# A change to a kernel

A Trainium2 kernel in raw Bass. Each change is traced through the code before it is run; then its result is given, and at the end why.

## The inputs

From the reference program:

~~~python
kernel_name = 'mk_adj_ffn_d1_adj_r2_1599d5'
~~~

The reference program's inputs, by name, type and shape:

~~~text
x: float32 [8, 1024, 128]
adj: float32 [8, 1024, 1024]
L0_gnn_epsilon: float32 []
L0_gnn_W1: float32 [128, 512]
L0_gnn_b1: float32 [512]
L0_gnn_rms_weight: float32 [512]
L0_gnn_W2: float32 [512, 128]
L0_gnn_b2: float32 [128]
L0_ffn_Wg: float32 [8, 128]
L0_ffn_bg: float32 [8]
L0_ffn_W1: float32 [8, 512, 128]
L0_ffn_b1: float32 [8, 512]
L0_ffn_W2: float32 [8, 128, 512]
L0_ffn_b2: float32 [8, 128]
~~~

## The kernel

This version passes the check below. Parts that the changes do not touch are left out, as marked.

~~~python
from contextlib import ExitStack
import numpy as np
import concourse.bass as bass
from concourse import mybir
FP32 = mybir.dt.float32
BF16 = mybir.dt.bfloat16
I32 = mybir.dt.int32
ALU = mybir.AluOpType
ACT = mybir.ActivationFunctionType
AX = mybir.AxisListType
P = 128
def build(nc, x, adj, eps, W1, b1, rms_w, W2, b2, Wg, bg, F1, fb1, F2, fb2, out):
    B, N, D = x.shape
    H = W1.shape[1]
    E = Wg.shape[0]
    TOK = B * N
    NT = TOK // P
    TPB = N // P
    GT = 4
    GTOK = GT * P
    NG = NT // GT
    GPB = TPB // GT
    assert GPB == 2
    HC = H // P
    TILE = 256
    J = TILE // P
    NTILE = (2 * TOK + E * (TILE - 1)) // TILE
    MAXT = TOK // TILE
    R = TOK + TILE
    SPARE = NTILE - 2 * TOK // TILE
    ROW = D + 1
    NOWHERE = 1.0e6
    CW1, CB1, CW2, CB2 = 0, H, H + HC, H + HC + H
    WROW = CB2 + D
    BIG = 3.0e38
    slots = nc.dram_tensor("slots", [E * R + SPARE * TILE, ROW], FP32, kind="Internal").ap()
    pairs_out = nc.dram_tensor("pairs_out", [2 * TOK, D], FP32, kind="Internal").ap()
    ctx = ExitStack()
    with ctx:
        def sb(name, shape, dt=FP32):
            return ctx.enter_context(nc.sbuf_tensor(name, shape, dt))
        def sem(name):
            return ctx.enter_context(nc.semaphore(name))
        x_all = sb("x_all", [P, NT, D])
        adj_in = [sb(f"adj_in{i}", [P, GT, N]) for i in range(2)]
        adjT = sb("adjT", [P, 4, GTOK])
        xn = sb("xn", [P, TPB, D])
        aggT = [sb(f"aggT{i}", [P, GTOK]) for i in range(2)]
        hb = sb("hb", [P, GT, H])
        hn = sb("hn", [P, GT, H])
        siluT = sb("siluT", [P, HC, GTOK])
        rows = [sb(f"rows{i}", [P, 2, GT, ROW]) for i in range(2)]
        xn2T = sb("xn2T", [P, GTOK])
        weights = sb("weights", [P, E, WROW])
# ... lines 55 to 57 left out
        b2s = sb("b2s", [P, D])
        bgs = sb("bgs", [P, E])
        epss = sb("epss", [P, 1])
        NS = HC + E * HC + E
        small = sb("small", [NS, D])
        smallT = sb("smallT", [P, NS])
        rmsT, fb1T, WgT = smallT[:, 0:HC], smallT[:, HC:HC + E * HC], smallT[:, HC + E * HC:NS]
        ident = sb("ident", [P, P])
# ... lines 66 to 72 left out
        place_id = sb("place_id", [P, 2, NT])
        pad_rows = sb("pad_rows", [P, J, ROW])
        ss = sb("ss", [P, GT])
        rms_var = sb("rms_var", [P, GT])
        rms_rstd = sb("rms_rstd", [P, GT])
        st1 = sb("st1", [P, TPB, 6])
        mv1 = sb("mv1", [P, TPB, 2])
        ve1 = sb("ve1", [P, TPB])
        rstd1 = sb("rstd1", [P, TPB])
        st2 = sb("st2", [P, GT, 6])
        mv2 = sb("mv2", [P, GT, 2])
        ve2 = sb("ve2", [P, GT])
        rstd2 = sb("rstd2", [P, GT])
# ... lines 86 to 96 left out
        dest = [sb(f"dest{i}", [P, 2, GT], I32) for i in range(2)]
# ... lines 98 to 124 left out
        def bank(name):
            return ctx.enter_context(nc.psum_tensor(name, [P, 512], FP32))
# ... lines 127 to 129 left out
        ps_y = bank("ps_y")
        ps_x = bank("ps_x")
        ps_g = bank("ps_g")
        s_x0 = sem("x0_in")
        s_xr = sem("x_rest_in")
        s_adj = [sem(f"adj_in_sem{i}") for i in range(2)]
        s_const = sem("const_in")
        s_F1 = sem("F1_in")
        s_F2 = sem("F2_in")
        s_fb2 = sem("fb2_in")
        s_ident = sem("ident_ready")
        s_made = sem("constants_made")
        s_smallT = sem("small_transposed")
        s_smallc = sem("small_copied")
        s_epsid = sem("eps_ident_ready")
        s_epsadd = sem("eps_added")
# ... lines 146 to 152 left out
        s_hb = sem("hb_ready")
        s_ss = sem("squares_summed")
        s_rms = sem("rms_rstd_ready")
        s_hn = sem("hn_ready")
        s_hT = sem("hn_transposed")
# ... lines 158 to 160 left out
        s_xb = sem("x_plus_b2_ready")
# ... lines 162 to 164 left out
        s_rs2 = sem("ln2_rstd_ready")
        s_row1 = sem("rows_first_ready")
        s_row2 = sem("rows_second_ready")
        s_xT = sem("xn2_transposed")
        s_xTc = sem("xn2T_ready")
        s_gate = sem("gate_done")
        s_both = sem("choices_ready")
        s_rank = sem("ranks_done")
        s_base = sem("base_updated")
        s_dest = sem("dest_ready")
        s_scat = [sem(f"rows_scattered{i}") for i in range(2)]
        s_dve = sem("dve_order")
        s_act = sem("act_order")
        s_pool = sem("pool_order")
        s_turn = sem("pool_turns")
        s_spare = sem("spare_rows_filled")
        s_tails = sem("tails_filled")
        s_table = sem("table_ready")
        s_wT = sem("weights_transposed")
        s_wTa = sem("weights_copied_act")
        s_wTd = sem("weights_copied_dve")
        s_fb1c = sem("fb1_copied")
        s_slot = [sem(f"slot_in{i}") for i in range(4)]
        s_wcur = [sem(f"wcur_in{i}") for i in range(4)]
# ... lines 189 to 205 left out
        def wait(eng, s, v):
            if not (isinstance(v, int) and v <= 0):
                eng.wait_ge(s, v)
        class Order:
            def __init__(self, eng, s, links):
                self.eng, self.s, self.links, self.base, self.k = eng, s, links, 0, 0
            def step(self, base):
                self.base, self.k = base, 0
            def link(self, ins):
                self.k += 1
                ins.then_inc(self.s, 1)
                self.eng.wait_ge(self.s, self.base + self.k)
            def end(self):
                assert self.k <= self.links, self.k
                if self.k < self.links:
                    self.eng.sem_inc(self.s, self.links - self.k)
        def first_part(eng, step, last):
            def peeled(g):
                step(g, g % 2, g // 2)
            for g in range(4):
                peeled(g)
            with eng.Fori(2, B - 1) as b:
                for par in range(2):
                    step(b * 2 + par, par, b)
            for g in range(NG - 2, last + 1):
                peeled(g)
        def has(g, lag):
            return not isinstance(g, int) or 0 <= g - lag < NG
        LOOPED = (NTILE - 4) // 4
        def second_part(eng, step, lag):
            for t in range(4):
                step(t, t)
            with eng.Fori(1, 1 + LOOPED) as i:
                for k in range(4):
                    step(i * 4 + k, k)
            for t in range(4 + 4 * LOOPED, NTILE + lag):
                step(t, t % 4)
        def live(t, lag):
            return not isinstance(t, int) or 0 <= t - lag < NTILE
        def turn(t, k, n):
            return (t - k % n) // n if isinstance(t, int) else None
        block = ctx.enter_context(nc.Block())
        @block.sync
        def _(sp):
            sp.dma_start(x_all[:, 0:TPB, :], x_t[:, 0:TPB, :]).then_inc(s_x0, 16)
            sp.dma_start(adj_in[0][:, :, :], adj_g[0]).then_inc(s_adj[0], 16)
            sp.dma_start(adj_in[1][:, :, :], adj_g[1]).then_inc(s_adj[1], 16)
            sp.dma_start(x_all[:, TPB:NT, :], x_t[:, TPB:NT, :]).then_inc(s_xr, 16)
            with sp.Fori(1, B) as b:
                for par in range(2):
                    sp.wait_ge(s_tp, b * (2 * TPB) + (par - 1) * TPB)
                    sp.dma_start(adj_in[par][:, :, :],
                                 adj_g[bass.ds(b * 2 + par, 1)].rearrange("o p t m -> (o p) t m")
                                 ).then_inc(s_adj[par], 16)
            sp.wait_ge(s_tp, TPB * (NG - 1))
            sp.dma_start(F1raw, F1.rearrange("e (c p) d -> p (e c) d", p=P)).then_inc(s_F1, 16)
            sp.wait_ge(s_tp, TPB * NG)
            sp.dma_start(F2raw, F2.rearrange("e d h -> d e h")).then_inc(s_F2, 16)
            sp.wait_ge(s_table, 1)
            for e in range(E):
                row = sp.value_load(tail[0:1, e:e + 1], min_val=e * R, max_val=e * R + TOK)
                sp.dma_start(slots[bass.ds(row, TILE), :].rearrange("(p j) c -> p j c", j=J),
                             pad_rows[:, :, :]).then_inc(s_tails, 16)
            sp.wait_ge(s_tails, 16 * E)
            sp.wait_ge(s_spare, 16 * SPARE)
            sp.wait_ge(s_scat[0], 16 * GT * NG)
            sp.wait_ge(s_scat[1], 16 * GT * NG)
            sp.wait_ge(s_wTa, E)
            sp.wait_ge(s_wTd, E)
            sp.wait_ge(s_fb1c, 1)
            sp.wait_ge(s_fb2, 16)
            def load(t, k):
                expert = sp.value_load(table[0:1, 0, bass.ds(t, 1)], min_val=0, max_val=E - 1)
                first = sp.value_load(table[0:1, 1, bass.ds(t, 1)], min_val=0,
                                      max_val=E * R + (SPARE - 1) * TILE)
                wait(sp, s_eT, t - 3)
                wait(sp, s_goes, t - 3)
                sp.dma_start(slot[k][:, :, :], slots[bass.ds(first, TILE), :]
                             .rearrange("(p j) c -> p j c", j=J)).then_inc(s_slot[k], 16)
                wait(sp, s_l2, t - 3)
                wait(sp, s_ye, t - 3)
                sp.dma_start(wcur[k],
                             weights[:, bass.ds(expert, 1), :].rearrange("p o w -> p (o w)")
                             ).then_inc(s_wcur[k], 16)
            second_part(sp, load, 0)
            for b in range(B):
                if b == 0:
                    for k in range(4):
                        n = (NTILE + 3 - k) // 4
                        sp.wait_ge(s_ysc[k], 16 * J * n)
                if b >= 2:
                    sp.wait_ge(s_out, b - 1)
                for c in range(2):
                    sp.dma_start(Yin[b % 2][:, c, :, :], y_t[:, c, b * TPB:(b + 1) * TPB, :]).then_inc(s_yin[b % 2], 16)
        @block.tensor
        def _(pe):
            pe.wait_ge(s_const, 16 * 10)
            pe.wait_ge(s_ident, 1)
            pe.transpose(ps_g[:, 0:NS], small[:, :], ident[0:NS, 0:NS]).then_inc(s_smallT, 1)
            def step(g, par, b):
                def T(m):
                    if m == 0:
                        pe.wait_ge(s_epsadd, 4 * g + 4)
                    wait(pe, s_evD if m % 2 else s_evA, 4 * g + m // 2)
                    for j in range(GT):
                        ins = pe.transpose(ps_t[m % 2][:, j * P:(j + 1) * P],
                                           adj_in[par][:, j, m * P:(m + 1) * P], ident[:, :])
                    ins.then_inc(s_tp, 1)
                def M(m):
                    if m == 0:
                        if par == 0:
                            pe.wait_ge(s_xn, b + 1)
                        wait(pe, s_agg, g)
                    pe.wait_ge(s_evD if m % 2 else s_evA, 4 * g + m // 2 + 1)
                    pe.matmul(ps_agg[:, :], xn[:, m, :], adjT[:, m % 4, :],
                              start=(m == 0), stop=(m == TPB - 1)).then_inc(s_mm, 1)
                def tm(m):
                    if has(g, 0):
                        T(m)
                        if m >= 1:
                            M(m - 1)
                tm(0)
                tm(1)
                tm(2)
                if has(g, 2):
                    q = g - 2
                    pe.wait_ge(s_row1, q + 1)
                    for j in range(GT):
                        ins = pe.transpose(ps_x[:, j * P:(j + 1) * P], rows[par][:, 0, j, 0:D], ident[:, :])
                    ins.then_inc(s_xT, 1)
                if has(g, 1):
                    q = g - 1
                    pe.wait_ge(s_agg, q + 1)
                    for j in range(GT):
                        if j < 2:
                            wait(pe, s_silu, 4 * q - 1 + j)
                        else:
                            pe.wait_ge(s_hb, 4 * q + j - 1)
                        pe.matmul(ps_h[j % 2][:, :], aggT[1 - par][:, j * P:(j + 1) * P], W1s[:, :],
                                  start=True, stop=True).then_inc(s_h, 1)
                tm(3)
                if has(g, 2):
                    q = g - 2
                    pe.wait_ge(s_xTc, q + 1)
                    if isinstance(q, int) and q == 0:
                        pe.wait_ge(s_smallc, 1)
                    wait(pe, s_base, q)
                    for j in range(GT):
                        ins = pe.matmul(ps_g[:, j * E:(j + 1) * E], xn2T[:, j * P:(j + 1) * P], WgT,
                                        start=True, stop=True)
                    ins.then_inc(s_gate, 1)
                tm(4)
                tm(5)
                if has(g, 1):
                    q = g - 1
                    pe.wait_ge(s_hn, q + 1)
                    for c in range(HC):
                        if c >= 2:
                            pe.wait_ge(s_silu, 4 * q + c - 1)
                        for j in range(GT):
                            ins = pe.transpose(ps_h[c % 2][:, j * P:(j + 1) * P],
                                               hn[:, j, c * P:(c + 1) * P], ident[:, :])
                        ins.then_inc(s_hT, 1)
                tm(6)
                if has(g, 2):
                    q = g - 2
# ... lines 372 to 379 left out
                    ins.then_inc(s_rank, 1)
                tm(7)
                if has(g, 1):
                    q = g - 1
                    pe.wait_ge(s_silu, 4 * q + 4)
                    wait(pe, s_x1, q)
                    for j in range(GT):
                        for c in range(HC):
                            ins = pe.matmul(ps_y[:, j * P:(j + 1) * P], siluT[:, c, j * P:(j + 1) * P],
                                            W2s[:, c, :], start=(c == 0), stop=(c == HC - 1))
                    ins.then_inc(s_y, 1)
                if has(g, 0):
                    M(TPB - 1)
            first_part(pe, step, NG + 1)
            pe.wait_ge(s_F1, 16)
            pe.wait_ge(s_F2, 16)
            for e in range(E):
                if e == 0:
                    pe.wait_ge(s_evA, 4 * NG)
                    pe.wait_ge(s_evD, 4 * NG)
                wait(pe, s_wTa, e)
                for c in range(HC):
                    ins = pe.transpose(ps_t[0][:, c * P:(c + 1) * P], F1raw[:, e * HC + c, :], ident[:, :])
                ins.then_inc(s_wT, 1)
                wait(pe, s_wTd, e)
                for c in range(HC):
                    ins = pe.transpose(ps_t[1][:, c * P:(c + 1) * P], F2raw[:, e, c * P:(c + 1) * P], ident[:, :])
                ins.then_inc(s_wT, 1)
# ... lines 408 to 410 left out
            def tile(t, k):
                if live(t, 0):
                    pe.wait_ge(s_slot[k], 16 * (t // 4 + 1) if isinstance(t, int) else t * 4 + (16 - 4 * k))
                    wait(pe, s_eTc, t - 1)
                    for j in range(J):
                        ins = pe.transpose(ps_e[k % 2][:, j * P:(j + 1) * P], slot[k][:, j, 0:D], ident[:, :])
                    ins.then_inc(s_eT, 1)
                if live(t, 1):
# ... lines 419 to 422 left out
                    for c in range(HC):
                        wait(pe, s_reluD if c % 2 else s_reluA, 2 * (u - 1) + c // 2 + 1)
                        pe.matmul(ps_1[c][:, 0:TILE], wcur[ku][:, CW1 + c * P:CW1 + (c + 1) * P],
                                  xeT[ku % 2][:, :], start=True, stop=True).then_inc(s_l1, 1)
                if live(t, 2):
                    u, ku = t - 2, (k - 2) % 4
# ... lines 429 to 431 left out
                    for j in range(J):
                        for c in range(HC):
                            ins = pe.matmul(ps_2[ku % 2][:, j * P:(j + 1) * P], hT[ku % 2][:, c, j * P:(j + 1) * P],
                                            wcur[ku][:, CW2 + c * D:CW2 + (c + 1) * D],
                                            start=(c == 0), stop=(c == HC - 1))
                    ins.then_inc(s_l2, 1)
            second_part(pe, tile, 2)
        @block.scalar
        def _(act):
            act.dma_start(small[0:HC, :], rms_w.rearrange("(c p) -> c p", p=P)).then_inc(s_const, 16)
            act.dma_start(small[HC:HC + E * HC, :], fb1.rearrange("e (c p) -> (e c) p", p=P)).then_inc(s_const, 16)
            act.dma_start(small[HC + E * HC:NS, :], Wg[:, :]).then_inc(s_const, 16)
            act.dma_start(epss[:, :], eps.to_broadcast([P, 1])).then_inc(s_const, 16)
            act.dma_start(W1s[:, :], W1[:, :]).then_inc(s_const, 16)
            act.dma_start(b1s[:, :], b1[None, :].to_broadcast([P, H])).then_inc(s_const, 16)
            act.dma_start(b2s[:, :], b2[None, :].to_broadcast([P, D])).then_inc(s_const, 16)
            act.dma_start(bgs[:, :], bg[None, :].to_broadcast([P, E])).then_inc(s_const, 16)
            act.dma_start(W2s[:, 0:2, :], W2[0:H // 2, :].rearrange("(c p) d -> p c d", p=P)).then_inc(s_const, 16)
            act.dma_start(W2s[:, 2:4, :], W2[H // 2:H, :].rearrange("(c p) d -> p c d", p=P)).then_inc(s_const, 16)
            act.dma_start(weights[:, :, CB2:CB2 + D], fb2[None, :, :].to_broadcast([P, E, D])).then_inc(s_fb2, 16)
            def step(g, par, b):
                def evac(m):
                    if has(g, 0):
                        act.wait_ge(s_tp, TPB * g + m + 1)
                        wait(act, s_mm, TPB * g + m - 3)
                        act.activation(adjT[:, m % 4, :], ps_t[m % 2][:, :], ACT.Copy).then_inc(s_evA, 1)
                evac(0)
                evac(2)
                if has(g, 2):
                    q = g - 2
                    act.wait_ge(s_xT, q + 1)
                    wait(act, s_gate, q)
                    act.activation(xn2T[:, :], ps_x[:, :], ACT.Copy).then_inc(s_xTc, 1)
                    act.wait_ge(s_row1, q + 1)
                    act.activation(rows[par][:, 1, :, 0:D], rows[par][:, 0, :, 0:D], ACT.Copy).then_inc(s_row2, 1)
                if has(g, 1):
                    q = g - 1
                    wait(act, s_rms, q)
                    wait(act, s_hT, 4 * q)
                    for j in range(GT):
                        act.wait_ge(s_hb, 4 * q + j + 1)
                        act.activation(hn[:, j, :], hb[:, j, :], ACT.Square,
                                       accum_out=ss[:, j:j + 1]).then_inc(s_ss, 1)
                evac(4)
                if has(g, 1):
                    q = g - 1
                    wait(act, s_y, q)
                    for c in range(HC):
                        act.wait_ge(s_hT, 4 * q + c + 1)
                        act.activation(siluT[:, c, :], ps_h[c % 2][:, :], ACT.Silu,
                                       scale=rmsT[:, c:c + 1]).then_inc(s_silu, 1)
                evac(6)
            act.wait_ge(s_smallc, 1)
            act.activation(weights[:, :, CB1:CB1 + HC], fb1T.rearrange("p (e c) -> p e c", c=HC),
                           ACT.Copy).then_inc(s_fb1c, 1)
            first_part(act, step, NG + 1)
            for e in range(E):
                act.wait_ge(s_wT, 2 * e + 1)
                act.activation(weights[:, e, CW1:CW1 + H], ps_t[0][:, :], ACT.Copy).then_inc(s_wTa, 1)
            ps_1 = [ps_agg, ps_h[0], ps_h[1], ps_x]
            def tile(t, k):
                if live(t, 1):
                    u, ku = t - 1, (k - 1) % 4
                    for c in (0, 2):
                        act.wait_ge(s_l1, 4 * u + c + 1)
                        wait(act, s_l2, u - 1)
                        act.activation(hT[ku % 2][:, c, :], ps_1[c][:, 0:TILE], ACT.Relu,
                                       bias=wcur[ku][:, CB1 + c:CB1 + c + 1]).then_inc(s_reluA, 1)
            second_part(act, tile, 1)
            act.wait_ge(s_base, NG)
            act.activation(prob[:, 1, :], gap[:, :], ACT.Exp).then_inc(s_exp, 1)
            for b in range(B):
                act.wait_ge(s_out, b + 1)
                act.dma_start(out_t[:, b * TPB:(b + 1) * TPB, :],
                              x_all[:, b * TPB:(b + 1) * TPB, :]).then_inc(s_stored, 16)
            act.wait_ge(s_stored, 16 * B)
        @block.gpsimd
        def _(pool):
# ... lines 510 to 522 left out
            pool.iota(place_id[:, :, :], [[TOK, 2], [P, NT]], base=0, channel_multiplier=1,
                      allow_small_or_imprecise_dtypes=True)
            pool.iota(falling[:, :, :], [[0, GT], [-1, E]], base=E, channel_multiplier=0,
                      allow_small_or_imprecise_dtypes=True)
            pool.iota(base0[:, :], [[R, E]], base=0, channel_multiplier=0, allow_small_or_imprecise_dtypes=True)
            pool.iota(step_k[:, :, :], [[0, E], [TILE, MAXT]], base=0, channel_multiplier=0,
                      allow_small_or_imprecise_dtypes=True)
            pool.iota(t_idx[:, :, :], [[1, NTILE], [0, E]], base=0, channel_multiplier=0,
                      allow_small_or_imprecise_dtypes=True)
            pool.iota(upto[:, :, :], [[1, E], [-1, E]], base=0, channel_multiplier=0,
                      allow_small_or_imprecise_dtypes=True)
            order.link(pool.memset(pad_rows[:, :, D:D + 1], NOWHERE))
            pool.memset(both_pad := both[:, GT:GT + 1, :], 0.0).then_inc(s_made, 1)
            pool.wait_ge(s_const, 16 * 10)
            order.link(pool.tensor_scalar(eps_ident[:, :], ident[:, :], epss[:, 0:1], 1.0, ALU.mult, ALU.mult))
            for n in range(SPARE):
                r = E * R + n * TILE
                pool.dma_start(slots[r:r + TILE, :].rearrange("(p j) c -> p j c", j=J),
                               pad_rows[:, :, :]).then_inc(s_spare, 16)
            def inv_sqrt(square_, eps_, scratch, result, n, s_done):
                order.link(pool.tensor_tensor(scratch, square_, eps_[:, 0:n], ALU.add))
                pool.tensor_tensor(result, scratch, minus_half[:, 0:n], ALU.pow).then_inc(s_done, 1)
            def add_eps(g, par, b):
                pool.wait_ge(s_adj[par], 16 * b + 16)
                for j in range(GT):
                    col = (par * GT + j) * P
                    pool.tensor_tensor(adj_in[par][:, j, col:col + P], adj_in[par][:, j, col:col + P],
                                       eps_ident[:, :], ALU.add).then_inc(s_epsadd, 1)
            def x_plus_b2(b):
                xv = x_all[:, bass.ds(b * TPB, TPB), :] if not isinstance(b, int) else x_all[:, b * TPB:(b + 1) * TPB, :]
                pool.tensor_tensor(xv, xv, b2s[:, None, :].broadcast_to([P, TPB, D]), ALU.add).then_inc(s_xb, 1)
            pool.wait_ge(s_mv1, 1)
            inv_sqrt(mv1[:, :, 1], ln_eps, ve1[:, :], rstd1[:, :], TPB, s_rs1)
            add_eps(0, 0, 0)
            order.end()
            def step(g, par, b):
                order.step((g + 1) * 4)
                if has(g, 3):
                    pool.wait_ge(s_dest, g - 2)
                    pool.wait_ge(s_row2, g - 2)
                if has(g, 1):
                    q = g - 1
                    pool.wait_ge(s_ss, 4 * q + 4)
                    wait(pool, s_hn, q)
                    inv_sqrt(ss[:, :], rms_eps, rms_var[:, :], rms_rstd[:, :], GT, s_rms)
                if has(g, -1):
                    add_eps(g + 1, 1 - par, b + par)
                if par == 0 and has(g, 0):
                    pool.wait_ge(s_xn, b + 1)
                    pool.sem_inc(s_turn, 1)
                    x_plus_b2(b)
                if has(g, 3):
                    for c in range(2):
                        for j in range(GT):
                            pool.indirect_dma_start(
                                out=slots, out_offset=bass.IndirectOffsetOnAxis(ap=dest[1 - par][:, c, j:j + 1], axis=0),
                                in_=rows[1 - par][:, c, j, :], in_offset=None,
                                bounds_check=E * R - 1, oob_is_err=True).then_inc(s_scat[1 - par], 16)
                if par == 1 and has(g, -1):
                    pool.wait_ge(s_mv1, b + 2)
                    inv_sqrt(mv1[:, :, 1], ln_eps, ve1[:, :], rstd1[:, :], TPB, s_rs1)
                if has(g, 1):
                    q = g - 1
                    pool.wait_ge(s_mv2, q + 1)
                    wait(pool, s_row1, q)
                    inv_sqrt(mv2[:, :, 1], ln_eps, ve2[:, :], rstd2[:, :], GT, s_rs2)
                order.end()
            first_part(pool, step, NG + 2)
            def scatter(t, k):
                if live(t, 2):
                    u, ku = t - 2, (k - 2) % 4
                    pool.wait_ge(s_ye, u + 1)
                    pool.sem_inc(s_turn, 1)
                    for j in range(J):
                        pool.indirect_dma_start(
                            out=pairs_out, out_offset=bass.IndirectOffsetOnAxis(ap=goes[ku][:, j:j + 1], axis=0),
                            in_=ye[ku][:, j, :], in_offset=None,
                            bounds_check=2 * TOK - 1, oob_is_err=False).then_inc(s_ysc[ku], 16)
            second_part(pool, scatter, 2)
        @block.vector
        def _(dve):
            order = Order(dve, s_dve, 21)
            order.step(0)
            def ln1_stats(b):
                for j in range(TPB):
                    t = b * TPB + j
                    src = x_all[:, t, :] if isinstance(b, int) else x_all[:, bass.ds(t, 1), :].rearrange("p o d -> p (o d)")
                    ins = dve.bn_stats(st1[:, j, :], src)
                order.link(ins)
                wait(dve, s_rs1, b)
            def ln1_aggregate(b):
                for j in range(TPB):
                    ins = dve.bn_aggr(mv1[:, j, :], st1[:, j, :])
                ins.then_inc(s_mv1, 1)
            def ln1_norm(b):
                dve.wait_ge(s_rs1, b + 1)
                for j in range(TPB):
                    t = b * TPB + j
                    src = x_all[:, t, :] if isinstance(b, int) else x_all[:, bass.ds(t, 1), :].rearrange("p o d -> p (o d)")
                    ins = dve.tensor_scalar(xn[:, j, :], src, mv1[:, j, 0:1], rstd1[:, j:j + 1],
                                            ALU.subtract, ALU.mult)
                ins.then_inc(s_xn, 1)
            dve.wait_ge(s_x0, 16)
            ln1_stats(0)
            ln1_aggregate(0)
            dve.wait_ge(s_made, 1)
            dve.tensor_copy(base[:, :], base0[:, :])
            dve.tensor_scalar(upto[:, :, :], upto[:, :, :], 0.0, None, ALU.is_ge)
            dve.wait_ge(s_smallT, 1)
            dve.tensor_copy(smallT[:, :], ps_g[:, 0:NS]).then_inc(s_smallc, 1)
            ln1_norm(0)
            order.end()
            def step(g, par, b):
                order.step((g + 1) * 21)
                def evac(m):
                    if has(g, 0):
                        dve.wait_ge(s_tp, TPB * g + m + 1)
                        wait(dve, s_mm, TPB * g + m - 3)
                        dve.tensor_copy(adjT[:, m % 4, :], ps_t[m % 2][:, :]).then_inc(s_evD, 1)
                evac(1)
                if has(g, 1):
                    q = g - 1
                    for j in range(GT):
                        dve.wait_ge(s_h, 4 * q + j + 1)
                        dve.tensor_tensor(hb[:, j, :], ps_h[j % 2][:, :], b1s[:, :], ALU.add).then_inc(s_hb, 1)
                evac(3)
                if has(g, 1):
# ... lines 650 to 652 left out
                    for j in range(GT):
                        ins = dve.tensor_scalar(hn[:, j, :], hb[:, j, :], rms_rstd[:, j:j + 1], float(H) ** 0.5,
                                                ALU.mult, ALU.mult)
                    ins.then_inc(s_hn, 1)
                evac(5)
                if has(g, 2):
                    q = g - 2
                    dve.wait_ge(s_gate, q + 1)
                    order.link(dve.tensor_tensor(score[:, :, :], ps_g[:, 0:GT * E].rearrange("p (t e) -> p t e", e=E),
                                                 bgs[:, None, :].broadcast_to([P, GT, E]), ALU.add))
# ... lines 663 to 685 left out
                if has(g, 2):
                    q = g - 2
                    dve.wait_ge(s_rank, q + 1)
                    order.link(dve.tensor_tensor(place[:, :, :], ps_g[:, 0:GT * E].rearrange("p (t e) -> p t e", e=E),
                                                 base[:, None, :].broadcast_to([P, GT, E]), ALU.add))
                    dve.tensor_tensor(base[:, :], base[:, :], ps_g[:, GT * E:(GT + 1) * E], ALU.add).then_inc(s_base, 1)
                    order.link(dve.tensor_tensor(picked[:, :, :, :], onehot[:, :, :, :],
                                                 place[:, None, :, :].broadcast_to([P, 2, GT, E]), ALU.mult))
                    wait(dve, s_scat[par], (q // 2) * 128 if isinstance(q, int) else (q - par) * 64)
                    with nc.allow_low_precision(reason="sums of whole numbers below 2**24, one of them not zero"):
                        dve.tensor_reduce(dest[par][:, :, :].rearrange("p c t -> p (c t)"),
# ... lines 697 to 709 left out
                if has(g, 0):
                    dve.wait_ge(s_mm, TPB * g + TPB)
                    wait(dve, s_h, 4 * (g - 1))
                    dve.tensor_copy(aggT[par][:, :], ps_agg[:, :]).then_inc(s_agg, 1)
                if par == 1 and has(g, -1):
                    ln1_norm(b + 1)
                if has(g, 1):
                    q = g - 1
                    def tok(j):
                        t = q * GT + j
                        return x_all[:, t, :] if isinstance(q, int) else x_all[:, bass.ds(t, 1), :].rearrange("p o d -> p (o d)")
                    for j in range(GT):
                        ins = dve.bn_stats(st2[:, j, :], tok(j))
                    order.link(ins)
                    wait(dve, s_scat[1 - par], (q // 2) * 128 if isinstance(q, int) else (q - (1 - par)) * 64)
                    pv = place_id[:, :, q * GT:(q + 1) * GT] if isinstance(q, int) else place_id[:, :, bass.ds(q * GT, GT)]
                    dve.tensor_copy(rows[1 - par][:, :, :, D], pv)
                    for j in range(GT):
                        ins = dve.bn_aggr(mv2[:, j, :], st2[:, j, :])
                    ins.then_inc(s_mv2, 1)
                    dve.wait_ge(s_rs2, q + 1)
                    for j in range(GT):
                        ins = dve.tensor_scalar(rows[1 - par][:, 0, j, 0:D], tok(j), mv2[:, j, 0:1], rstd2[:, j:j + 1],
                                                ALU.subtract, ALU.mult)
                    ins.then_inc(s_row1, 1)
                order.end()
            first_part(dve, step, NG + 1)
            order.step((NG + 3) * 21)
            dve.wait_ge(s_base, NG)
            dve.tensor_copy(tail[:, :], base[0:1, :])
            order.link(dve.tensor_tensor(t_cnt[:, :], base[0:1, :], base0[0:1, :], ALU.subtract))
            order.link(dve.tensor_tensor(t_gt[:, :, :], t_cnt[:, :, None].broadcast_to([1, E, MAXT]), step_k[:, :, :], ALU.is_gt))
            order.link(dve.tensor_reduce(t_nt[:, :], t_gt[:, :, :], AX.X, ALU.add))
            order.link(dve.tensor_tensor(t_m[:, :, :], t_nt[:, None, :].broadcast_to([1, E, E]), upto[:, :, :], ALU.mult))
            order.link(dve.tensor_reduce(t_end[:, :], t_m[:, :, :], AX.X, ALU.add))
            order.link(dve.tensor_tensor(t_ge[:, :, :], t_idx[:, :, :], t_end[:, None, :].broadcast_to([1, NTILE, E]), ALU.is_ge))
            order.link(dve.tensor_tensor(t_gn[:, :, :], t_ge[:, :, :], t_nt[:, None, :].broadcast_to([1, NTILE, E]), ALU.mult))
            dve.tensor_reduce(t_e[:, :], t_ge[:, :, :], AX.X, ALU.add)
# ... lines 748 to 750 left out
            dve.scalar_tensor_tensor(table[:, 1, :], t_e[:, :], float(R), t_o[:, :], ALU.mult, ALU.add)
            dve.tensor_scalar(table[:, 0, :], t_e[:, :], float(E - 1), None, ALU.min).then_inc(s_table, 1)
            order.end()
            for e in range(E):
                dve.wait_ge(s_wT, 2 * e + 2)
                dve.tensor_copy(weights[:, e, CW2:CW2 + H], ps_t[1][:, :]).then_inc(s_wTd, 1)
            ps_e = [ps_t[0], ps_t[1]]
            ps_1 = [ps_agg, ps_h[0], ps_h[1], ps_x]
            ps_2 = [ps_y, ps_g]
            def tile(t, k):
                if live(t, 0):
                    dve.wait_ge(s_eT, t + 1)
                    wait(dve, s_ysc[k], (t // 4) * 16 * J if isinstance(t, int) else (t - k) * (4 * J))
                    dve.tensor_copy(goes[k][:, :], slot[k][:, :, D]).then_inc(s_goes, 1)
                    wait(dve, s_l1, 4 * (t - 1))
                    dve.tensor_copy(xeT[k % 2][:, :], ps_e[k % 2][:, 0:TILE]).then_inc(s_eTc, 1)
                if live(t, 1):
                    u, ku = t - 1, (k - 1) % 4
# ... lines 769 to 774 left out
                if live(t, 2):
                    u, ku = t - 2, (k - 2) % 4
                    dve.wait_ge(s_l2, u + 1)
                    wait(dve, s_ysc[ku], (u // 4) * 16 * J if isinstance(u, int) else (u - ku) * (4 * J))
                    dve.tensor_tensor(ye[ku][:, :, :], ps_2[ku % 2][:, 0:TILE].rearrange("p (j d) -> p j d", d=D),
                                      wcur[ku][:, None, CB2:CB2 + D].broadcast_to([P, J, D]), ALU.add).then_inc(s_ye, 1)
            second_part(dve, tile, 2)
            order.step((NG + 4) * 21)
# ... lines 783 to 796 left out
_INS = ["x", "adj", "L0_gnn_epsilon", "L0_gnn_W1", "L0_gnn_b1", "L0_gnn_rms_weight", "L0_gnn_W2", "L0_gnn_b2",
        "L0_ffn_Wg", "L0_ffn_bg", "L0_ffn_W1", "L0_ffn_b1", "L0_ffn_W2", "L0_ffn_b2"]
def kernel(**inputs):
# ... lines 800 to 803 left out
    for name in _INS:
# ... lines 805 to 808 left out
        args.append(nc.dram_tensor(f"in_{name}", a.shape, mybir.dt.from_np(a.dtype), kind="ExternalInput").ap())
    shape = inputs["x"].shape
    args.append(nc.dram_tensor("out_0", shape, FP32, kind="ExternalOutput").ap())
# ... lines 812 to 815 left out
~~~

## The check

Each version is built for the chip and then run in the instruction-level simulator with its race detector on. The run must end, and the outputs must be finite and agree with the reference within bounds. A version can fail by a data race, a semaphore race, a deadlock, NaN or inf, wrong values, a read of memory that it has not written, or a refusal by the build. The simulator fills memory that was never written with NaN and refuses most reads of bytes that still belong to an earlier tile. The race detector takes semaphore waits and drains, with what follows from them, as order. Queue order serves between TensorE's matmuls and transposes, except in the row-tile case below; on another engine it does not order a compute instruction's write after an earlier compute instruction's read, whatever the distance. It also counts as data races, when nothing orders them, two engines on one PSUM bank and 32-partition quadrant, reads included; two matmuls from different row tiles of one tiling mode into one bank and quadrant; and two Pool instructions in which different Q7 cores both read or both write the same 16 partitions, the cores being counted from each operand's start partition. A wait on an engine's compute instruction covers its earlier compute instructions. Most reads of SBUF or PSUM bytes last written under another tensor's name are refused, padding included.

## Change 1, to the kernel above

~~~diff
--- before.py
+++ after.py
@@ -134,6 +134,7 @@
         s_xr = sem("x_rest_in")
         s_adj = [sem(f"adj_in_sem{i}") for i in range(2)]
         s_const = sem("const_in")
+        s_eps = sem("eps_in")
         s_F1 = sem("F1_in")
         s_F2 = sem("F2_in")
         s_fb2 = sem("fb2_in")
@@ -177,6 +178,7 @@
         s_act = sem("act_order")
         s_pool = sem("pool_order")
         s_turn = sem("pool_turns")
+        s_turn_dve = sem("dve_turns")
         s_spare = sem("spare_rows_filled")
         s_tails = sem("tails_filled")
         s_table = sem("table_ready")
@@ -247,9 +249,11 @@
         block = ctx.enter_context(nc.Block())
         @block.sync
         def _(sp):
+            sp.dma_start(epss[:, :], eps.to_broadcast([P, 1])).then_inc(s_eps, 16)
             sp.dma_start(x_all[:, 0:TPB, :], x_t[:, 0:TPB, :]).then_inc(s_x0, 16)
             sp.dma_start(adj_in[0][:, :, :], adj_g[0]).then_inc(s_adj[0], 16)
             sp.dma_start(adj_in[1][:, :, :], adj_g[1]).then_inc(s_adj[1], 16)
+            sp.wait_ge(s_const, 16 * 9)
             sp.dma_start(x_all[:, TPB:NT, :], x_t[:, TPB:NT, :]).then_inc(s_xr, 16)
             with sp.Fori(1, B) as b:
                 for par in range(2):
@@ -299,9 +303,7 @@
                     sp.dma_start(Yin[b % 2][:, c, :, :], y_t[:, c, b * TPB:(b + 1) * TPB, :]).then_inc(s_yin[b % 2], 16)
         @block.tensor
         def _(pe):
-            pe.wait_ge(s_const, 16 * 10)
             pe.wait_ge(s_ident, 1)
-            pe.transpose(ps_g[:, 0:NS], small[:, :], ident[0:NS, 0:NS]).then_inc(s_smallT, 1)
             def step(g, par, b):
                 def T(m):
                     if m == 0:
@@ -327,12 +329,6 @@
                 tm(0)
                 tm(1)
                 tm(2)
-                if has(g, 2):
-                    q = g - 2
-                    pe.wait_ge(s_row1, q + 1)
-                    for j in range(GT):
-                        ins = pe.transpose(ps_x[:, j * P:(j + 1) * P], rows[par][:, 0, j, 0:D], ident[:, :])
-                    ins.then_inc(s_xT, 1)
                 if has(g, 1):
                     q = g - 1
                     pe.wait_ge(s_agg, q + 1)
@@ -346,6 +342,13 @@
                 tm(3)
                 if has(g, 2):
                     q = g - 2
+                    pe.wait_ge(s_row1, q + 1)
+                    for j in range(GT):
+                        ins = pe.transpose(ps_x[:, j * P:(j + 1) * P], rows[par][:, 0, j, 0:D], ident[:, :])
+                    ins.then_inc(s_xT, 1)
+                tm(4)
+                if has(g, 2):
+                    q = g - 2
                     pe.wait_ge(s_xTc, q + 1)
                     if isinstance(q, int) and q == 0:
                         pe.wait_ge(s_smallc, 1)
@@ -354,7 +357,6 @@
                         ins = pe.matmul(ps_g[:, j * E:(j + 1) * E], xn2T[:, j * P:(j + 1) * P], WgT,
                                         start=True, stop=True)
                     ins.then_inc(s_gate, 1)
-                tm(4)
                 tm(5)
                 if has(g, 1):
                     q = g - 1
@@ -390,6 +392,9 @@
                     ins.then_inc(s_y, 1)
                 if has(g, 0):
                     M(TPB - 1)
+                if isinstance(g, int) and g == 0:
+                    pe.wait_ge(s_const, 16 * 9)
+                    pe.transpose(ps_g[:, 0:NS], small[:, :], ident[0:NS, 0:NS]).then_inc(s_smallT, 1)
             first_part(pe, step, NG + 1)
             pe.wait_ge(s_F1, 16)
             pe.wait_ge(s_F2, 16)
@@ -438,10 +443,10 @@
             second_part(pe, tile, 2)
         @block.scalar
         def _(act):
+            act.wait_ge(s_adj[0], 16)
             act.dma_start(small[0:HC, :], rms_w.rearrange("(c p) -> c p", p=P)).then_inc(s_const, 16)
             act.dma_start(small[HC:HC + E * HC, :], fb1.rearrange("e (c p) -> (e c) p", p=P)).then_inc(s_const, 16)
             act.dma_start(small[HC + E * HC:NS, :], Wg[:, :]).then_inc(s_const, 16)
-            act.dma_start(epss[:, :], eps.to_broadcast([P, 1])).then_inc(s_const, 16)
             act.dma_start(W1s[:, :], W1[:, :]).then_inc(s_const, 16)
             act.dma_start(b1s[:, :], b1[None, :].to_broadcast([P, H])).then_inc(s_const, 16)
             act.dma_start(b2s[:, :], b2[None, :].to_broadcast([P, D])).then_inc(s_const, 16)
@@ -457,6 +462,14 @@
                         act.activation(adjT[:, m % 4, :], ps_t[m % 2][:, :], ACT.Copy).then_inc(s_evA, 1)
                 evac(0)
                 evac(2)
+                if has(g, 1):
+                    q = g - 1
+                    wait(act, s_rms, q)
+                    wait(act, s_hT, 4 * q)
+                    for j in range(GT):
+                        act.wait_ge(s_hb, 4 * q + j + 1)
+                        act.activation(hn[:, j, :], hb[:, j, :], ACT.Square,
+                                       accum_out=ss[:, j:j + 1]).then_inc(s_ss, 1)
                 if has(g, 2):
                     q = g - 2
                     act.wait_ge(s_xT, q + 1)
@@ -464,15 +477,11 @@
                     act.activation(xn2T[:, :], ps_x[:, :], ACT.Copy).then_inc(s_xTc, 1)
                     act.wait_ge(s_row1, q + 1)
                     act.activation(rows[par][:, 1, :, 0:D], rows[par][:, 0, :, 0:D], ACT.Copy).then_inc(s_row2, 1)
-                if has(g, 1):
-                    q = g - 1
-                    wait(act, s_rms, q)
-                    wait(act, s_hT, 4 * q)
-                    for j in range(GT):
-                        act.wait_ge(s_hb, 4 * q + j + 1)
-                        act.activation(hn[:, j, :], hb[:, j, :], ACT.Square,
-                                       accum_out=ss[:, j:j + 1]).then_inc(s_ss, 1)
                 evac(4)
+                if isinstance(g, int) and g == 1:
+                    act.wait_ge(s_smallc, 1)
+                    act.activation(weights[:, :, CB1:CB1 + HC], fb1T.rearrange("p (e c) -> p e c", c=HC),
+                                   ACT.Copy).then_inc(s_fb1c, 1)
                 if has(g, 1):
                     q = g - 1
                     wait(act, s_y, q)
@@ -481,9 +490,6 @@
                         act.activation(siluT[:, c, :], ps_h[c % 2][:, :], ACT.Silu,
                                        scale=rmsT[:, c:c + 1]).then_inc(s_silu, 1)
                 evac(6)
-            act.wait_ge(s_smallc, 1)
-            act.activation(weights[:, :, CB1:CB1 + HC], fb1T.rearrange("p (e c) -> p e c", c=HC),
-                           ACT.Copy).then_inc(s_fb1c, 1)
             first_part(act, step, NG + 1)
             for e in range(E):
                 act.wait_ge(s_wT, 2 * e + 1)
@@ -533,12 +539,8 @@
                       allow_small_or_imprecise_dtypes=True)
             order.link(pool.memset(pad_rows[:, :, D:D + 1], NOWHERE))
             pool.memset(both_pad := both[:, GT:GT + 1, :], 0.0).then_inc(s_made, 1)
-            pool.wait_ge(s_const, 16 * 10)
+            pool.wait_ge(s_eps, 16)
             order.link(pool.tensor_scalar(eps_ident[:, :], ident[:, :], epss[:, 0:1], 1.0, ALU.mult, ALU.mult))
-            for n in range(SPARE):
-                r = E * R + n * TILE
-                pool.dma_start(slots[r:r + TILE, :].rearrange("(p j) c -> p j c", j=J),
-                               pad_rows[:, :, :]).then_inc(s_spare, 16)
             def inv_sqrt(square_, eps_, scratch, result, n, s_done):
                 order.link(pool.tensor_tensor(scratch, square_, eps_[:, 0:n], ALU.add))
                 pool.tensor_tensor(result, scratch, minus_half[:, 0:n], ALU.pow).then_inc(s_done, 1)
@@ -555,6 +557,16 @@
             inv_sqrt(mv1[:, :, 1], ln_eps, ve1[:, :], rstd1[:, :], TPB, s_rs1)
             add_eps(0, 0, 0)
             order.end()
+            for n in range(SPARE):
+                r = E * R + n * TILE
+                pool.dma_start(slots[r:r + TILE, :].rearrange("(p j) c -> p j c", j=J),
+                               pad_rows[:, :, :]).then_inc(s_spare, 16)
+            def scatter_rows(g, par, c):
+                for j in range(GT):
+                    pool.indirect_dma_start(
+                        out=slots, out_offset=bass.IndirectOffsetOnAxis(ap=dest[1 - par][:, c, j:j + 1], axis=0),
+                        in_=rows[1 - par][:, c, j, :], in_offset=None,
+                        bounds_check=E * R - 1, oob_is_err=True).then_inc(s_scat[1 - par], 16)
             def step(g, par, b):
                 order.step((g + 1) * 4)
                 if has(g, 3):
@@ -572,12 +584,7 @@
                     pool.sem_inc(s_turn, 1)
                     x_plus_b2(b)
                 if has(g, 3):
-                    for c in range(2):
-                        for j in range(GT):
-                            pool.indirect_dma_start(
-                                out=slots, out_offset=bass.IndirectOffsetOnAxis(ap=dest[1 - par][:, c, j:j + 1], axis=0),
-                                in_=rows[1 - par][:, c, j, :], in_offset=None,
-                                bounds_check=E * R - 1, oob_is_err=True).then_inc(s_scat[1 - par], 16)
+                    scatter_rows(g, par, 0)
                 if par == 1 and has(g, -1):
                     pool.wait_ge(s_mv1, b + 2)
                     inv_sqrt(mv1[:, :, 1], ln_eps, ve1[:, :], rstd1[:, :], TPB, s_rs1)
@@ -586,6 +593,8 @@
                     pool.wait_ge(s_mv2, q + 1)
                     wait(pool, s_row1, q)
                     inv_sqrt(mv2[:, :, 1], ln_eps, ve2[:, :], rstd2[:, :], GT, s_rs2)
+                if has(g, 3):
+                    scatter_rows(g, par, 1)
                 order.end()
             first_part(pool, step, NG + 2)
             def scatter(t, k):
@@ -603,11 +612,11 @@
         def _(dve):
             order = Order(dve, s_dve, 21)
             order.step(0)
+            def token_tile(t):
+                return x_all[:, t, :] if isinstance(t, int) else x_all[:, bass.ds(t, 1), :].rearrange("p o d -> p (o d)")
             def ln1_stats(b):
                 for j in range(TPB):
-                    t = b * TPB + j
-                    src = x_all[:, t, :] if isinstance(b, int) else x_all[:, bass.ds(t, 1), :].rearrange("p o d -> p (o d)")
-                    ins = dve.bn_stats(st1[:, j, :], src)
+                    ins = dve.bn_stats(st1[:, j, :], token_tile(b * TPB + j))
                 order.link(ins)
                 wait(dve, s_rs1, b)
             def ln1_aggregate(b):
@@ -617,9 +626,7 @@
             def ln1_norm(b):
                 dve.wait_ge(s_rs1, b + 1)
                 for j in range(TPB):
-                    t = b * TPB + j
-                    src = x_all[:, t, :] if isinstance(b, int) else x_all[:, bass.ds(t, 1), :].rearrange("p o d -> p (o d)")
-                    ins = dve.tensor_scalar(xn[:, j, :], src, mv1[:, j, 0:1], rstd1[:, j:j + 1],
+                    ins = dve.tensor_scalar(xn[:, j, :], token_tile(b * TPB + j), mv1[:, j, 0:1], rstd1[:, j:j + 1],
                                             ALU.subtract, ALU.mult)
                 ins.then_inc(s_xn, 1)
             dve.wait_ge(s_x0, 16)
@@ -628,8 +635,6 @@
             dve.wait_ge(s_made, 1)
             dve.tensor_copy(base[:, :], base0[:, :])
             dve.tensor_scalar(upto[:, :, :], upto[:, :, :], 0.0, None, ALU.is_ge)
-            dve.wait_ge(s_smallT, 1)
-            dve.tensor_copy(smallT[:, :], ps_g[:, 0:NS]).then_inc(s_smallc, 1)
             ln1_norm(0)
             order.end()
             def step(g, par, b):
@@ -640,6 +645,16 @@
                         wait(dve, s_mm, TPB * g + m - 3)
                         dve.tensor_copy(adjT[:, m % 4, :], ps_t[m % 2][:, :]).then_inc(s_evD, 1)
                 evac(1)
+                if has(g, 2):
+                    q = g - 2
+                    wait(dve, s_scat[par], (q // 2) * 128 if isinstance(q, int) else (q - par) * 64)
+                    pv = place_id[:, :, q * GT:(q + 1) * GT] if isinstance(q, int) else place_id[:, :, bass.ds(q * GT, GT)]
+                    dve.tensor_copy(rows[par][:, :, :, D], pv)
+                    dve.wait_ge(s_rs2, q + 1)
+                    for j in range(GT):
+                        ins = dve.tensor_scalar(rows[par][:, 0, j, 0:D], token_tile(q * GT + j), mv2[:, j, 0:1],
+                                                rstd2[:, j:j + 1], ALU.subtract, ALU.mult)
+                    ins.then_inc(s_row1, 1)
                 if has(g, 1):
                     q = g - 1
                     for j in range(GT):
@@ -713,25 +728,18 @@
                     dve.tensor_copy(aggT[par][:, :], ps_agg[:, :]).then_inc(s_agg, 1)
                 if par == 1 and has(g, -1):
                     ln1_norm(b + 1)
-                if has(g, 1):
-                    q = g - 1
-                    def tok(j):
-                        t = q * GT + j
-                        return x_all[:, t, :] if isinstance(q, int) else x_all[:, bass.ds(t, 1), :].rearrange("p o d -> p (o d)")
-                    for j in range(GT):
-                        ins = dve.bn_stats(st2[:, j, :], tok(j))
+                if isinstance(g, int) and g == 0:
+                    dve.wait_ge(s_smallT, 1)
+                    dve.tensor_copy(smallT[:, :], ps_g[:, 0:NS]).then_inc(s_smallc, 1)
+                if has(g, 1):
+                    q = g - 1
+                    for j in range(GT):
+                        ins = dve.bn_stats(st2[:, j, :], token_tile(q * GT + j))
                     order.link(ins)
-                    wait(dve, s_scat[1 - par], (q // 2) * 128 if isinstance(q, int) else (q - (1 - par)) * 64)
-                    pv = place_id[:, :, q * GT:(q + 1) * GT] if isinstance(q, int) else place_id[:, :, bass.ds(q * GT, GT)]
-                    dve.tensor_copy(rows[1 - par][:, :, :, D], pv)
+                    dve.sem_inc(s_turn_dve, 1)
                     for j in range(GT):
                         ins = dve.bn_aggr(mv2[:, j, :], st2[:, j, :])
                     ins.then_inc(s_mv2, 1)
-                    dve.wait_ge(s_rs2, q + 1)
-                    for j in range(GT):
-                        ins = dve.tensor_scalar(rows[1 - par][:, 0, j, 0:D], tok(j), mv2[:, j, 0:1], rstd2[:, j:j + 1],
-                                                ALU.subtract, ALU.mult)
-                    ins.then_inc(s_row1, 1)
                 order.end()
             first_part(dve, step, NG + 1)
             order.step((NG + 3) * 21)
~~~

### Trace

1. Hunks in order.
 - New semaphores `s_eps` and `s_turn_dve`.
 - SP: `epss` is loaded first on `s_eps`; `s_const >= 144` is now waited before the rest of `x_all`.
 - PE: the opening `s_const >= 160` wait and the `small` transpose leave; the transpose (into `ps_g`) returns at the end of step 0 behind `s_const >= 144`. The `ps_x` transposes move after tm(3), the gate matmuls after tm(4).
 - ACT: `s_adj[0] >= 16` before the constant DMAs; nine of them on `s_const`; squares before the `xn2T` copy; the `fb1T` copy into `weights` moves into step 1.
 - Pool: `s_const >= 160` becomes `s_eps >= 16`; spare-row DMAs move after `order.end()`; row scatters split into two halves.
 - DVE: `token_tile` helper; the `s_smallT` wait and `smallT` copy move to the end of step 0; rows of LN2 move to the next step, after evac(1); `sem_inc(s_turn_dve, 1)` before `bn_aggr`.

2. Count of `s_const`. ACT now issues rms_w, fb1, Wg, W1, b1, b2, bg and W2 twice: nine DMAs, 144. Waits of `16 * 9` ask for all of them, so no partial count is relied on. `fb2` is on its own `s_fb2`. The count agrees.

3. Could the start deadlock? ACT waits `s_adj[0] >= 16`, from an SP DMA issued before SP's own `s_const` wait. SP then waits for ACT's nine DMAs, which ACT issues without waiting for SP's later work. PE step 0 needs `s_epsadd` from Pool, which needs `s_eps` and `s_adj[0]`, both issued earlier. No cycle here.

4. What did the removed `pe.wait_ge(s_const, 160)` cover on PE? `W1s`, `W2s` and `small`. `W1s` is first read in step 1 (`has(1, 1)`), after the step 0 wait of 144. `W2s` is also read from step 1. `small` is transposed right behind the wait. `ident` is still behind `s_ident`. These close.

5. DVE constants. `b1s` is first read in `hb`, step 1, after `dve.wait_ge(s_h, 1)`; that matmul follows PE's wait, so the order carries. `bgs` is read after `s_gate`. `smallT` is copied at the end of step 0 after `s_smallT >= 1`; ACT reads `rmsT` after `act.wait_ge(s_smallc, 1)` in step 1, ahead of the silu loop. The gate matmul at q = 0 waits `s_smallc`, so `ps_g` is also free by then.

6. Pool constants. The removed `pool.wait_ge(s_const, 16 * 10)` was the only printed wait on `s_const` there. Which constants does Pool read? `epss`, covered by `s_eps`, and `b2s`, in `pool.tensor_tensor(xv, xv, b2s[:, None, :]...)` of `x_plus_b2`. Who orders `b2s` now?
 `b2s` is written by `act.dma_start(b2s[:, :], ...).then_inc(s_const, 16)`, issued after `s_adj[0]` reaches 16.
 Pool at step(0, 0, 0): `has(0, 3)` and `has(0, 1)` are false. `has(0, -1)` is true, so `add_eps(1, 1, 0)` waits `s_adj[1] >= 16`. Then par == 0: `pool.wait_ge(s_xn, 1)`, `sem_inc(s_turn, 1)`, `x_plus_b2(0)`.

7. Does `s_xn >= 1` bring the constants along? Its producer is `ln1_norm(0)` in the DVE preamble. DVE waits there: `s_x0 >= 16`, the order link, `s_made >= 1`, `s_rs1 >= 1`. Before the change, `dve.wait_ge(s_smallT, 1)` stood before `ln1_norm(0)`, and `s_smallT` came from PE behind `s_const >= 160`; that second path is removed too. `s_rs1` comes from Pool, behind `s_mv1` and `s_eps`. `s_made` comes from Pool memsets and iotas. None passes through `s_const`.
 Does `s_adj[1] >= 16` help? That DMA is issued by SP before SP's `s_const` wait, so it knows nothing of `b2s`. The Trainium skill's DMA page says that DMAs share the same 16 engines and that only the full completion count says that all of a DMA's data has landed. So the `b2s` DMA and Pool's read in step 0 have no order. The preamble lines of Pool left out lie before the removed wait and before ACT's gated constants are of use; the printed wait they preceded was the one meant for them.
 In time, Pool waits for the second adj load (a [128, 4, N] fp32 tile), while the small `b2s` load starts when the first has landed, so the bytes may well be there. The detector counts order by waits, and there is none. This is a data race on `b2s`, with a read of unwritten bytes as the alternative if the load is late.

8. Spare rows: `pad_rows` was made by earlier linked Pool work, and its last column's memset is in `order.link`. Moving the DMAs later weakens nothing. `s_spare` is still waited on SP.

9. LN2 rows. At step g with q = g - 2, DVE waits `s_scat[par]` for group q - 2 = g - 4, scattered at Pool step g - 1, both halves, the second at its end. For g = 6, q = 4: (4 // 2) * 128 = 256, which is 16 DMAs of 16, groups 0 and 2; Pool scatters group 2 at step 5. Pool step 5's waits are `s_mv2 >= 5`, given at the end of DVE step 5, and `s_row1 >= 4`, given early in DVE step 5. No cycle. In the loop, (q - par) * 64 at q = 4 gives 256, the same.
 `mv2` is read by the row scaling before the next `bn_aggr`; between them stands `order.link` on later DVE work. `rstd2` is rewritten by Pool only after `s_row1 >= q`.

10. PE and ACT order in a middle step g = 5. PE: tm(0..2), h matmuls, tm(3), ps_x, tm(4), gate, tm(5). ACT: evac(0), evac(2), squares, xn2T, evac(4). Squares need `s_hb`, which DVE gives after the rows and before evac(3). T(4) needs `s_evA` 22, given by evac(2). M(3) needs `s_evD` 22, given by evac(3). The gate needs `s_xTc`, issued before evac(4). All advance. `rows[par]` column D and `rows[par][:, 1]` are behind `s_scat` and `s_row1` as before.

11. Weighing. The rest of the reordering closes. The one open place is `b2s`: both routes from `s_const` to Pool's first `x_plus_b2` were removed, and no new wait replaces them. It stands on every schedule as an unordered write and read in step 0, early in the run. A read of bytes not yet written is possible only with a late load, so it ranks below. The forecast is a data race on `b2s` between ACT's DMA and Pool's add.

Verdict before the run: it fails with a data race (chance of passing: 6 in 100).

### Result

The version failed with a data race.

~~~text
RaceCondition: Single-core race (core 0)
READ(b2s) without proper synchronization with prior op WRITE(b2s) that updates const_in to 96, but this READ only waited on const_in >= 0. The prior op is SDMA packets on HWDGE queue of Activation (qActDynamicHW) engines 0,1,2,3,4,5,6,7,8,9,10,11,12,13,14,15 (#5 on engine 0).
Prior Instruction I-2097 : ACT DMACopy out=[dt.float32@b2s_set:[[128, 128], [1, 128]]] in=[dt.float32@in_L0_gnn_b2_set:[[0, 128], [1, 128]]] queue=qActDynamicHW mode=Copy oob_is_err=True cce_op=AluOpType.bypass single_packet=False ant_dge_precooked=True  update:S[const_in]+=16
Current Instruction I-2636 :  PL TensorTensor out=[dt.float32@x_all_set:[[8192, 128], [1, 1024]]] in=[dt.float32@x_all_set:[[8192, 128], [1, 1024]], dt.float32@b2s_set:[[128, 128], [0, 8], [1, 128]]] op=AluOpType.add  update:S[x_plus_b2_ready]++1
~~~

## Trying a fix

Steps 6 and 7 already found this fault: `const_in` is `s_const`, the write to `b2s` is ACT's DMA, whose increment brings it to 96, and I-2636 is the add in `x_plus_b2`, with `const_in >= 0` waited. Pool itself needs the full 144 before that add.

~~~diff
--- before.py
+++ after.py
@@ -582,4 +582,5 @@
                 if par == 0 and has(g, 0):
                     pool.wait_ge(s_xn, b + 1)
+                    pool.wait_ge(s_const, 16 * 9)
                     pool.sem_inc(s_turn, 1)
                     x_plus_b2(b)
~~~

The wait for 144 counts all nine constant DMAs, so `b2s` has landed before each `x_plus_b2`. ACT issues them after only `s_adj[0]`, which depends on nothing Pool does later, so no cycle arises; later repeats of the wait are already met. `add_eps(1, 1, 0)` stays ahead of it. The count of order links does not change. The remaining risk is a second fault in the moved LN2 rows or behind left-out lines that this early race hid. Chance of passing: 88 in 100.

The patched version passed the check.

The run confirms that one wait for the nine loads, ahead of Pool's add, closes the race, and that no second fault was hidden in the simulator; the patched version was not run on a chip. It cures the fault. Pool now holds at its first `x_plus_b2` until all nine constant loads have landed, though only `b2s` is needed there; no part of the change is given up. The repeats in later even steps add no order.

## Why change 1 failed

The deciding rule is the check's: between a DMA's write and a Pool instruction's read, only waits and drains, with what follows from them, count as order. In the starting kernel, Pool's wait for 160 on `s_const` stood before the read, and `s_xn` carried PE's constant wait through `s_smallT` as well. The Trainium skill's page on DMA says that data has landed only at the full completion count, so a chip could add stale bytes when the load is late (not run).

The trace in hindsight. Steps 6 and 7 decided it: the first listed the lost `s_const` wait and named `b2s`, the second showed that neither `s_xn` nor `s_adj[1]` replaces it. Step 9 gives two of Pool step 5's waits as if they were all: `s_dest >= 3`, `s_row2 >= 3`, `s_ss >= 20`, `s_hn >= 4` and waits on `s_adj[0]` and `s_mv1` stand there too; that there is no cycle is borne out by the passing run. Step 7's remark on the left-out Pool preamble is a guess, and the message settles it for this read by reporting no `const_in` wait at all. Recounted: nine loads make 144; at g = 6 the scatter wait is 256, sixteen DMAs of 16; at g = 5 T(4) and M(3) each need 22. The reorderings closed in steps 3 to 5 and 8 to 10 stand in the patched version too, so its pass supports them in the simulator, together and not one by one.

To carry over. When a wait on a shared load semaphore is narrowed to one operand's own semaphore, list every other buffer loaded under the old count that the engine reads later, and check that a remaining wait, direct or through another engine, still covers each.
